# A change to a kernel

A Trainium2 kernel in Tile. Each change is traced through the code before it is run; then its result is given, and at the end why.

## The inputs

From the reference program:

~~~python
kernel_name = 'mk_flamingo_gated_d2_seqx_r2_d0c4ad'
~~~

The reference program's inputs, by name, type and shape:

~~~text
x: float32 [4, 1024, 1024]
ctx_2048: float32 [4, 1024, 1024]
g_xattn: float32 [2]
g_ffn: float32 [2]
L0_ffn_weight: float32 [1024, 1024]
L0_ffn_norm_weight: float32 [1024]
L1_ffn_router_w: float32 [1024, 8]
L1_ffn_Wa: float32 [8, 1024, 128]
L1_ffn_Wb: float32 [8, 128, 1024]
~~~

## The kernel

This version passes the check below. Parts that the changes do not touch are left out, as marked.

~~~python
import math
from contextlib import ExitStack
import concourse.bass as bass
import concourse.tile as tile
from concourse import bass_isa, mybir
from concourse.ap import dram_disjoint_views
from concourse.masks import make_identity, make_upper_triangular
from concourse._compat import with_exitstack
F32 = mybir.dt.float32
BF16 = mybir.dt.bfloat16
I32 = mybir.dt.int32
U32 = mybir.dt.uint32
# ... lines 13 to 16 left out
PSUM = bass.MemoryType.PSUM
DRAM = bass.MemoryType.DRAM
P = 128
D = 1024
NB = D // P
HALF = 512
NE = 8
TOP_K = 2
NC = 2 * NE
ORDERED = {
    mybir.EngineType.PE, mybir.EngineType.DVE, mybir.EngineType.Activation, mybir.EngineType.Pool,
}
W_COL, K_COL, B_COL, XW = D, D + 2, D + 3, D + 4
# ... lines 30 to 38 left out
MAGIC = 1.5 * 2.0**23
# ... lines 40 to 42 left out
def flamingo_kernel(
# ... lines 44 to 48 left out
    g_xattn: bass.AP,
    g_ffn: bass.AP,
    w_t: bass.AP,
    gamma: bass.AP,
    w_router: bass.AP,
    wa: bass.AP,
    wb: bass.AP,
    out: bass.AP,
):
    nc = tc.nc
    B, S, _ = x.shape
    NT = B * S // P
    TPB = S // P
# ... lines 62 to 64 left out
    const = ctx.enter_context(tc.tile_pool(name="const", bufs=1))
    small = ctx.enter_context(tc.tile_pool(name="small", bufs=4))
    dram = ctx.enter_context(tc.tile_pool(name="dram", bufs=1, space=DRAM))
    ident = const.tile([P, P], F32, name="ident")
    make_identity(nc, ident)
# ... lines 70 to 76 left out
    nc.gpsimd.memset(neg_magic, -MAGIC)
# ... lines 78 to 84 left out
    nc.sync.dma_start(gamma_sb, gamma.partition_broadcast(P))
    mean_all = const.tile([P, NT], F32, name="mean_all")
    a_all = const.tile([P, NT], F32, name="a_all")
    amax_all = const.tile([P, NT], F32, name="amax_all")
    w0T = const.tile([P, NB, D], BF16, name="w0T")
    w_scale = const.tile([P, 1], F32, name="w_scale")
    NTOK = NT * P
    LIST = NTOK // P
# ... lines 93 to 98 stand in the diff
    x1_dram = [dram.tile([P, D], F32, name=f"x1_{t}", tag=f"x1_{t}") for t in range(NT)]
    def power(dst, src, exponent):
        nc.gpsimd.tensor_tensor(dst, src, exponent, ALU.pow)
    def mean_var(src, name):
        st = small.tile([P, 2, 6], F32, tag="st", name=f"st_{name}")
        for j in range(2):
            nc.vector.bn_stats(st[:, j, :], src[:, j * HALF : (j + 1) * HALF])
        mv = small.tile([P, 2], F32, tag="mv", name=f"mv_{name}")
        nc.vector.bn_aggr(mv, st.rearrange("p a b -> p (a b)"))
        return mv
    def rsqrt_var(mv, name):
        ve = small.tile([P, 1], F32, tag="ve", name=f"ve_{name}")
        nc.vector.tensor_scalar(ve, mv[:, 1:2], LN_EPS, None, ALU.add)
# ... lines 112 to 114 left out
    def normalize(dst, src, mv, rstd, name, scale=1.0):
        if scale != 1.0:
            k = small.tile([P, 1], F32, tag="lnk", name=f"lnk_{name}")
            nc.vector.tensor_scalar(k, rstd, scale, None, ALU.mult)
        else:
            k = rstd
        nb = small.tile([P, 1], F32, tag="lnb", name=f"lnb_{name}")
        nc.vector.tensor_scalar(nb, mv[:, 0:1], k, -1.0, ALU.mult, ALU.mult)
        nc.scalar.activation(dst, src, AF.Identity, bias=nb, scale=k)
    def cols(k):
        return slice(k * P, (k + 1) * P)
    with ExitStack() as s1:
        w1 = s1.enter_context(tc.tile_pool(name="w1", bufs=2))
        wqp = s1.enter_context(tc.tile_pool(name="wqp", bufs=4))
        ps_t = s1.enter_context(tc.tile_pool(name="ps_t", bufs=2, space=PSUM))
        ps_m = s1.enter_context(tc.tile_pool(name="ps_m", bufs=3, space=PSUM))
# ... lines 131 to 133 left out
        NH = HALF // P
# ... lines 135 to 137 left out
        def total(src, name, mean=None, func=AF.Copy):
            tot = small.tile([P, 1], F32, tag=f"tot{func == AF.Copy}", name=f"tot_{name}")
            if mean is None:
                nc.scalar.activation(junk(), src, func, accum_out=tot)
# ... lines 142 to 144 left out
        class Fp8:
            def scales(self, amax, eps):
# ... lines 147 to 149 left out
                self.up = small.tile([P, NB], F32, tag=f"up{name[0]}", name=f"up_{name}")
# ... lines 151 to 154 left out
                self.down = small.tile([P, NB], F32, tag=f"down{name[0]}", name=f"down_{name}")
# ... lines 156 to 178 left out
        class Media(Fp8):
            def __init__(self, t):
                self.t, self.name = t, f"w{t}"
# ... lines 182 to 184 left out
            def range(self):
                rmax = small.tile([P, NB], F32, tag="rmaxw", name=f"rmax_{self.name}")
                nc.vector.tensor_reduce(
                    rmax, self.c.rearrange("p (b k) -> p b k", k=P), AX.X, ALU.max,
                    apply_absolute_value=True,
                )
                self.amax = small.tile([P, NB], F32, tag="bmax", name=f"bmax_{self.name}")
                nc.gpsimd.partition_all_reduce(self.amax, rmax, P, RED.max)
# ... lines 193 to 195 left out
            def quantize(self):
                self.scales(self.amax, W_EPS)
                self.round(self.c, self.size)
                b, hf, j = self.t // TPB, self.t % TPB // NH, self.t % NH
                if j == 0:
                    wqs[b, hf] = wqp.tile([P, NB, HALF], F32, tag="wq", name=f"wq_{b}_{hf}")
# ... lines 202 to 209 left out
        class Rows(Fp8):
            def __init__(self, t):
                self.t, self.name = t, f"x{t}"
# ... lines 213 to 227 left out
            def normalize(self):
                t = self.t
                nb = small.tile([P, 1], F32, tag="nba", name=f"nb_a{t}")
                nc.vector.tensor_scalar(nb, self.mu, self.rstd, -1.0, ALU.mult, ALU.mult)
                self.h = w1.tile([P, D], F32, tag="h", name=f"h_{t}")
                nc.scalar.activation(self.h, self.x, AF.Identity, bias=nb, scale=self.rstd)
                self.size = w1.tile([P, D], BF16, tag="sizex", name=f"size_{self.name}")
                nc.scalar.activation(self.size, self.x, AF.Abs, bias=nb, scale=self.rstd)
            def range(self):
                self.amax = small.tile([P, NB], F32, tag="amaxx", name=f"amax_{self.name}")
                nc.vector.tensor_reduce(
                    self.amax, self.h.rearrange("p (b k) -> p b k", k=P), AX.X, ALU.max,
                    apply_absolute_value=True,
                )
# ... lines 242 to 247 left out
            def transpose(self):
                self.pt = []
                for g in range(2):
                    pt = ps_t.tile([P, 4, P], F32, tag="pt", name=f"ptx_{self.t}_{g}")
                    for j in range(4):
                        nc.tensor.transpose(pt[:, j, :], self.hd[:, 4 * g + j, :], ident)
                    self.pt.append(pt)
            def take(self):
                self.hT = w1.tile([P, NB, P], F32, tag="hT", name=f"hT_{self.t}")
                for g in range(2):
                    nc.scalar.copy(self.hT[:, 4 * g : 4 * g + 4, :], self.pt[g])
# ... lines 259 to 325 left out
        rows = [Rows(t) for t in range(NT)]
# ... lines 327 to 329 left out
        def step(t):
            near, new, ahead, past = (at(rows, t + i) for i in (1, 2, 3, -1))
# ... lines 332 to 372 left out
            last = t - (NT - TPB)
# ... lines 374 to 389 left out
        with tc.manual_schedule(engines=ORDERED):
# ... lines 391 to 406 left out
            for t in range(1, TPB):
# ... lines 408 to 414 left out
                if t == 2:
                    stats(rows[1])
                elif t == 3:
                    rows[2].load()
                    rows[3].load()
                elif t == 5:
                    rows[1].range()
                    rows[1].quantize()
                    stats(rows[2])
            for t in range(NT):
                step(t)
            rows[NT - 1].residual()
            rows[NT - 1].spread()
            rows[NT - 1].factor()
            rows[NT - 1].extreme()
# ... lines 430 to 437 left out
    aq_all = const.tile([P, NT], F32, name="aq_all")
# ... lines 439 to 442 left out
    before = const.tile([P, P], BF16, name="before")
    make_upper_triangular(nc, before, 1.0, diag=False)
    ones16 = const.tile([P, P], BF16, name="ones16")
    nc.gpsimd.memset(ones16, 1.0)
    unit_i = const.tile([P, NU], I32, name="unit_i")
    nc.gpsimd.iota(unit_i, pattern=[[1, NU]], base=0, channel_multiplier=0)
    unit_f = const.tile([P, NU], F32, name="unit_f")
    nc.vector.tensor_copy(unit_f, unit_i)
    class_f = unit_f[:, 0:NC]
    token = const.tile([P, NT], I32, name="token")
    nc.gpsimd.iota(token, pattern=[[P, NT]], base=0, channel_multiplier=1)
    seen = const.tile([P, NC], BF16, name="seen")
    nc.gpsimd.memset(seen, 0.0)
# ... lines 456 to 468 stand in the diff
    )
    nc.sync.dma_start(list_dram[NROW : NROW + 1, :], nowhere[0:1, 0:P])
    zero = w2.tile([P, XW], F32, tag="u", name="zero", bufs=1)
# ... lines 472 to 478 stand in the diff
        nc.sync.dma_start(xs[t][:, 0:D], x1_dram[t])
    def load_keys(t):
        kvs[t] = w2.tile([P, D], F32, tag="kv", name=f"kv_{t}")
        nc.sync.dma_start(kvs[t], mr[t])
    def load_values(t):
        vTs[t] = w2.tile([P, NB, P], F32, tag="vT", name=f"vT_{t}")
        nc.sync.dma_start(vTs[t].rearrange("p k j -> p (k j)"), vr[t])
    def load_router():
        nc.sync.dma_start(wr_sb, w_router.rearrange("(k p) e -> p k e", p=P))
    def load_expert(e):
        nc.sync.dma_start(wa_sb[:, e, :, :], wa[e].rearrange("(k p) r -> p k r", p=P))
    def halves(hf):
        return slice(hf * HALF, (hf + 1) * HALF)
    class BitLinear:
        def __init__(self, t):
            self.t, self.x = t, xs[t][:, 0:D]
        def scale(self):
            t = self.t
            self.u = w2.tile([P, D], F32, tag="u", name=f"u2_{t}", bufs=1)
            nc.vector.scalar_tensor_tensor(
                self.u, self.x, mean_all[:, t : t + 1], gamma_sb, ALU.subtract, ALU.mult
# ... lines 500 to 505 left out
        def quantize(self):
            nc.vector.tensor_scalar(self.u, self.u, QN, MAGIC, ALU.max, ALU.add)
            self.q = w2.tile([P, D], BF16, tag="q16", name=f"q16_{self.t}", bufs=1)
            nc.scalar.activation(self.q, self.u, AF.Identity, bias=neg_magic)
        def transpose(self):
            self.pt = ps_t.tile([P, NB, P], BF16, tag="pt", name=f"ptq_{self.t}")
            for k in range(NB):
                nc.tensor.transpose(self.pt[:, k, :], self.q[:, k * P : (k + 1) * P], ident16)
            self.qT = w2.tile([P, NB, P], BF16, tag="qT16", name=f"qT16_{self.t}", bufs=1)
            nc.scalar.copy(self.qT, self.pt)
        def product(self, hf):
            cols = halves(hf)
            po = ps_a.tile([P, HALF], F32, tag="acc", name=f"f0_{self.t}_{hf}")
            for k in range(NB):
                nc.tensor.matmul(
                    po, self.qT[:, k, :], w0T[:, k, cols],
                    start=(k == 0), stop=(k == NB - 1),
                )
            self.po = po
        def add(self, hf):
            cols = halves(hf)
            nc.vector.scalar_tensor_tensor(
                self.x[:, cols], self.po, f0_scale, self.x[:, cols], ALU.mult, ALU.add
            )
        def moments(self):
            self.mv = mean_var(self.x, f"c{self.t}")
            self.rstd = rsqrt_var(self.mv, f"c{self.t}")
# ... lines 533 to 538 left out
        def queries(self):
            t = self.t
            qs[t] = w2.tile([P, D], F32, tag="q", name=f"q_{t}")
            nc.scalar.activation(qs[t], self.x, AF.Identity, bias=self.nb, scale=self.k)
    class Softmax:
        def __init__(self, t, mb):
            self.t, self.mb, self.name = t, mb, f"{t}_{mb}"
        def scores(self):
            t, mb, kv = self.t, self.mb, kvs[self.t]
            sc = ps_s.tile([P, D], F32, tag="sc", name=f"sc_{self.name}")
            for nh in range(2):
                nc.tensor.matmul(
                    sc[:, halves(nh)], qs[t][:, mb * P : (mb + 1) * P], kv[:, halves(nh)],
# ... lines 552 to 554 left out
            nc.vector.tensor_reduce(nmax, sc, AX.X, ALU.max, negate=True)
            self.rden = small.tile([P, 1], F32, tag="rden", name=f"rden_{self.name}")
            self.e = w2.tile([P, D], F32, tag="e", name=f"e_{self.name}", bufs=3)
            self.den = small.tile([P, 1], F32, tag="den", name=f"den_{self.name}")
            nc.scalar.activation(self.e, sc, AF.Exp, bias=nmax, accum_out=self.den)
        def total(self):
            nc.vector.reciprocal(self.rden, self.den)
        def weights(self):
            nc.scalar.activation(self.e, self.e, AF.Copy, scale=self.rden)
# ... lines 564 to 576 stand in the diff
                            eT[32 * q : 32 * q + 32, i, :, :],
                            sq[32 * i : 32 * i + 32, q, :, :, :].rearrange(
                                "a k j b -> a k (j b)"
                            ),
                        )
                eTs[t, hf] = eT
    sqs, eTs, avs = {}, {}, {}
    def attend(t, hf, piece):
        if piece == 0:
            avs[t] = ps_v.tile([P, HALF], F32, tag="av", name=f"av_{t}_{hf}")
        eT, po = eTs[t, hf], avs[t]
        for k in (2 * piece, 2 * piece + 1):
            nc.tensor.matmul(
                po.rearrange("p (j i b) -> p j i b", j=4, i=4),
                vTs[t][:, k, :],
                eT[:, :, k, :].rearrange("p i (j b) -> p j i b", j=4),
                start=(k == 0), stop=(k == NB - 1),
            )
    def attended(t, hf):
        cols, x = halves(hf), xs[t]
        nc.vector.scalar_tensor_tensor(
            x[:, cols], avs[t], tg_x1, x[:, cols], ALU.mult, ALU.add
        )
    class Route:
        def __init__(self, t):
            self.t, self.x = t, xs[t]
        def moments(self):
            t = self.t
            self.mv = mean_var(self.x, f"d{t}")
            ve = small.tile([P, 1], F32, tag="ve", name=f"ve_d{t}")
            nc.vector.tensor_scalar(ve, self.mv[:, 1:2], LN_EPS, None, ALU.add)
            self.rstd = self.x[:, K_COL : K_COL + 1]
            power(self.rstd, ve, neg_half)
            self.nrm = small.tile([P, 1], F32, tag="nrm", name=f"nrm_{t}")
            nc.gpsimd.tensor_scalar(
                self.nrm, self.mv[:, 1:2], self.rstd, self.rstd, ALU.mult, ALU.mult
            )
            power(self.nrm, self.nrm, half_c)
            nc.gpsimd.tensor_scalar(
                self.nrm, self.nrm, math.sqrt(D), NORM_EPS, ALU.mult, ALU.max
            )
        def normalize(self):
            t = self.t
            nb = self.x[:, B_COL : B_COL + 1]
            nc.vector.tensor_scalar(nb, self.mv[:, 0:1], self.rstd, -1.0, ALU.mult, ALU.mult)
            self.h = w2.tile([P, D], F32, tag="h", name=f"hm_{t}", bufs=1)
            nc.scalar.activation(
                self.h, self.x[:, 0:D], AF.Identity, bias=nb, scale=self.rstd
            )
        def transpose(self, g):
            if g == 0:
                self.hT = w2.tile([P, NB, P], F32, tag="mT", name=f"hmT_{self.t}", bufs=1)
            self.pt = ps_t.tile([P, 4, P], F32, tag="pt", name=f"pt_hmT_{self.t}_{g}")
            for j in range(4):
                k = 4 * g + j
                nc.tensor.transpose(
                    self.pt[:, j, :], self.h[:, k * P : (k + 1) * P], ident
                )
        def take(self, g):
            nc.scalar.copy(self.hT[:, 4 * g : 4 * g + 4, :], self.pt)
        def logits(self):
            self.pr = ps_a.tile([P, NE], F32, tag="acc", name=f"pr_{self.t}")
            for k in range(NB):
                nc.tensor.matmul(
                    self.pr, self.hT[:, k, :], wr_sb[:, k, :],
                    start=(k == 0), stop=(k == NB - 1),
                )
        def softmax(self):
            t = self.t
            nc.vector.reciprocal(self.nrm, self.nrm)
            lg = small.tile([P, NE], F32, tag="lg", name=f"lg_{t}")
            nc.vector.tensor_scalar(lg, self.pr, self.nrm, None, ALU.mult)
            lmax = small.tile([P, 1], F32, tag="lmax", name=f"lmax_{t}")
            nc.vector.tensor_reduce(lmax, lg, AX.X, ALU.max, negate=True)
            self.pe = small.tile([P, NE], F32, tag="pe", name=f"pe_{t}")
            self.den = small.tile([P, 1], F32, tag="rsum", name=f"rsum_{t}")
            nc.scalar.activation(self.pe, lg, AF.Exp, bias=lmax, accum_out=self.den)
        def choose(self):
# ... lines 655 to 659 left out
            idx = small.tile([P, 8], U32, tag="idx", name=f"idx_{t}")
            nc.vector.max_index(idx, top, pe)
            idf = small.tile([P, TOP_K], F32, tag="idf", name=f"idf_{t}")
            nc.vector.tensor_copy(idf, idx[:, 0:TOP_K])
            wsum = small.tile([P, 1], F32, tag="wsum", name=f"wsum_{t}")
            nc.vector.tensor_tensor(wsum, top[:, 0:1], top[:, 1:2], ALU.add)
# ... lines 666 to 668 left out
            nc.vector.tensor_scalar(rw[:, 2:3], top[:, 0:1], wsum, tg_f1, ALU.mult, ALU.mult)
            i0, i1 = idf[:, 0:1], idf[:, 1:2]
            rise = small.tile([P, 2], F32, tag="rise", name=f"rise_{t}")
            nc.gpsimd.tensor_scalar(rise[:, 0:1], i0, i1, None, ALU.is_lt)
            nc.gpsimd.tensor_scalar(rise[:, 1:2], i0, i1, None, ALU.is_gt)
            kept = small.tile([P, 2], F32, tag="kept", name=f"kept_{t}")
            nc.gpsimd.tensor_scalar(kept, rw[:, 0:2], rise[:, 0:1], None, ALU.mult)
# ... lines 676 to 682 stand in the diff
            nc.gpsimd.tensor_scalar(self.cls[:, 1:2], i0, i1, float(NE), ALU.max, ALU.add)
        def classify(self):
            self.oh = small.tile([P, NC], BF16, tag="oh", name=f"oh_{self.t}")
            for i in range(TOP_K):
                part = slice(i * NE, (i + 1) * NE)
                nc.vector.tensor_scalar(
                    self.oh[:, part], class_f[:, part], self.cls[:, i : i + 1], None,
                    ALU.is_equal,
                )
        def count(self):
            self.pk = ps_t.tile([P, NC], F32, tag="pt", name=f"pk_{self.t}")
            nc.tensor.matmul(self.pk, ones16, seen, start=True, stop=False)
            nc.tensor.matmul(self.pk, before, self.oh, start=False, stop=True)
        def enlist(self):
            t = self.t
            ahead = small.tile([P, NC], F32, tag="ahead", name=f"ahead_{t}")
            nc.vector.tensor_tensor(ahead, self.pk, self.oh, ALU.mult)
            nc.vector.tensor_tensor(seen, seen, self.oh, ALU.add)
            rank = small.tile([P, TOP_K], F32, tag="rank", name=f"rank_{t}")
            nc.vector.tensor_reduce(
                rank, ahead.rearrange("p (i e) -> p i e", i=TOP_K), AX.X, ALU.add
            )
            self.slot = small.tile([P, TOP_K], I32, tag="slot", name=f"slot_{t}")
            nc.vector.scalar_tensor_tensor(
                self.slot, self.cls, float(NTOK), rank, ALU.mult, ALU.add
            )
        def send(self):
# ... lines 710 to 716 stand in the diff
                )
    def step(t, mb, before):
        now = Softmax(t, mb) if 0 <= t < NT else None
        lin, lin2 = lins.get(t + 1), lins.get(t + 2)
        done = t - 1 if 0 < t <= NT else None
        route, listed = routes.get(t - 2), routes.get(t - 3)
        if route and mb == 3:
            route.transpose(0)
            route.take(0)
        if now:
            now.scores()
        if before:
            before.turn()
        if now:
            now.total()
            now.weights()
        if mb == 0:
            if listed:
                listed.count()
            if route:
                attended(t - 2, 1)
                route.moments()
        elif mb == 1:
            if lin:
                lin.product(1)
            if route:
                route.normalize()
            if listed:
                listed.enlist()
            if lin2:
                lin2.scale()
        elif mb == 2:
            if listed:
                listed.send()
            if lin:
                lin.add(1)
            if lin2:
                lin2.clip()
        elif mb == 3:
            if route:
                route.transpose(1)
                route.take(1)
            if lin:
                lin.moments()
        elif mb == 4:
            if done is not None:
                attended(done, 0)
            if lin2:
                lin2.quantize()
        elif mb == 5:
# ... lines 767 to 769 left out
            if route:
                route.softmax()
        elif mb == 6:
            if route:
                route.choose()
        elif mb == 7:
            if route:
                route.classify()
            if lin2:
                lin2.add(0)
        if done is not None:
            attend(done, mb // 4, mb % 4)
            if mb == 7:
                routes[done] = Route(done)
        if mb == 4 and route:
            route.logits()
        elif mb == 5 and lin2:
            lin2.transpose()
        elif mb == 6 and lin2:
            lin2.product(0)
        if mb == 0 and 0 <= t < NT:
            load_values(t)
        if mb == 2 and t + 3 < NT:
            load_rows(t + 3)
            lins[t + 3] = BitLinear(t + 3)
        if mb == 3 and 0 <= t + 1 < NT:
            load_keys(t + 1)
        if mb == 4 and t == 0:
            load_router()
# ... lines 799 to 942 stand in the diff
                )
# ... lines 944 to 987 stand in the diff
]
_OUTS = [((4, 1024, 1024), "float32")]
def kernel(**inputs):
    import numpy as _np
    import concourse.bacc as _bacc
    import concourse.tile as _tile
    from concourse import mybir as _mybir
# ... lines 995 to 1001 left out
    for name in _INS:
        a = _np.ascontiguousarray(inputs[name])
        arrays[f"in_{name}_dram"] = a
        args.append(
            nc.dram_tensor(
                f"in_{name}_dram", a.shape, _mybir.dt.from_np(a.dtype), kind="ExternalInput"
            ).ap()
        )
    for i, (shape, dtype) in enumerate(_OUTS):
        dt = _mybir.dt.from_np(_np.dtype(dtype))
        args.append(nc.dram_tensor(f"out_{i}_dram", shape, dt, kind="ExternalOutput").ap())
# ... lines 1013 to 1016 left out
~~~

## The check

Each version is built for the chip and then run in the instruction-level simulator with its race detector on. The run must end, and the outputs must be finite and agree with the reference within bounds. A version can fail by a data race, a semaphore race, a deadlock, NaN or inf, wrong values, a read of memory that it has not written, or a refusal by the build. The simulator fills memory that was never written with NaN and refuses most reads of bytes that still belong to an earlier tile. Tile gives a tile its slot at its first write; tiles of one tag take their slots in the order in which the code first writes them, while other ready work may be reordered; a deadlock over slots is found when the kernel is built.

## Change 1, to the kernel above

~~~diff
--- before.py
+++ after.py
@@ -93,6 +93,9 @@
     NROW = NC * LIST
     NS = (NTOK + (NE - 1) * (P - 1)) // P
     NU = 2 * NS
+    LATE = 3
+    EARLY = 12
+    assert EARLY <= ((NT - LATE) * P - (NE - 1) * (P - 1)) // P
     x3_dram = dram.tile([NTOK + 1, XW], F32, name="x3")
     x4_dram = dram.tile([NTOK + 1, D], F32, name="x4")
     list_dram = dram.tile([NROW + 1, P], I32, name="lists")
@@ -456,13 +459,15 @@
     wts = ctx.enter_context(tc.tile_pool(name="wts", bufs=1))
     wa_sb = wts.tile([P, NE, NB, P], F32, name="wa_sb")
     wr_sb = wts.tile([P, NB, NE], F32, name="wr_sb")
-    s2 = ExitStack()
-    w2 = s2.enter_context(tc.tile_pool(name="w2", bufs=2))
-    ps_s = s2.enter_context(tc.tile_pool(name="ps_s", bufs=2, space=PSUM))
-    ps_t = s2.enter_context(tc.tile_pool(name="ps_t2", bufs=1, space=PSUM))
-    ps_v = s2.enter_context(tc.tile_pool(name="ps_v", bufs=2, space=PSUM))
-    ps_a = s2.enter_context(tc.tile_pool(name="ps_a", bufs=1, space=PSUM))
-    nowhere = w2.tile([P, NROW], I32, tag="sq", name="nowhere")
+    eT_wb = wts.tile([P, 2, NE // 2 * D], F32, name="eT_wb")
+    eT_all = eT_wb.rearrange("p h (i k j) -> p h i k j", i=4, k=NB)
+    wb_sb = eT_wb.rearrange("p h (e d) -> p (h e) d", d=D)
+    w2 = ctx.enter_context(tc.tile_pool(name="w2", bufs=2))
+    ps_s = ctx.enter_context(tc.tile_pool(name="ps_s", bufs=2, space=PSUM))
+    ps_t = ctx.enter_context(tc.tile_pool(name="ps_t2", bufs=1, space=PSUM))
+    ps_v = ctx.enter_context(tc.tile_pool(name="ps_v", bufs=2, space=PSUM))
+    ps_a = ctx.enter_context(tc.tile_pool(name="ps_a", bufs=1, space=PSUM))
+    nowhere = w2.tile([P, NROW], I32, tag="kv", name="nowhere")
     nc.gpsimd.memset(nowhere, NTOK)
     nc.sync.dma_start(
         list_dram[0:NROW, :].rearrange("(p a) b -> p (a b)", p=P), nowhere
@@ -472,7 +477,10 @@
     nc.gpsimd.memset(zero, 0.0)
     nc.sync.dma_start(x3_dram[NTOK : NTOK + 1, :], zero[0:1, :])
     nc.sync.dma_start(x4_dram[NTOK : NTOK + 1, :], zero[0:1, 0:D])
-    lists = dram_disjoint_views(list_dram, TOP_K)
+    lists = dram_disjoint_views(list_dram, 2 * TOP_K)
+    x3_parts = dram_disjoint_views(x3_dram, 2)
+    def late(t):
+        return int(t >= NT - LATE)
     xs, kvs, qs, vTs = {}, {}, {}, {}
     def load_rows(t):
         xs[t] = w2.tile([P, XW], F32, tag="x", name=f"y_{t}", bufs=6)
@@ -564,13 +572,16 @@
         def turn(self):
             t, hf, j = self.t, self.mb // 4, self.mb % 4
             if j == 0:
-                sqs[t] = w2.tile([P, 4, NB, 4, 32], F32, tag="sq", name=f"sq_{t}_{hf}")
+                sq = w2.tile([P, 4, XW], F32, tag="sq", name=f"sq_{t}_{hf}")
+                sqs[t] = sq.rearrange("p i m -> p (i m)")[:, 0 : 4 * D].rearrange(
+                    "p (q k j b) -> p q k j b", q=4, k=NB, j=4
+                )
             sq = sqs[t]
             nc.vector.transpose(
                 sq[:, :, :, j, :], self.e.rearrange("p (k q a) -> p q k a", k=NB, q=4)
             )
             if j == 3:
-                eT = w2.tile([P, 4, NB, P], F32, tag="eT", name=f"eT_{t}_{hf}")
+                eT = eT_all[:, hf]
                 for i in range(4):
                     for q in range(4):
                         nc.sync.dma_start(
@@ -676,7 +687,7 @@
             moved = small.tile([P, 2], F32, tag="moved", name=f"moved_{t}")
             nc.gpsimd.tensor_scalar(moved, rw[:, 1:3], rise[:, 1:2], None, ALU.mult)
             nc.gpsimd.tensor_tensor(self.x[:, W_COL : W_COL + 2], kept, moved, ALU.add)
-            nc.sync.dma_start(x3_dram[t * P : (t + 1) * P, :], self.x)
+            nc.sync.dma_start(x3_parts[late(t)][t * P : (t + 1) * P, :], self.x)
             self.cls = small.tile([P, TOP_K], F32, tag="cls", name=f"cls_{t}")
             low = self.cls[:, 0:1]
             nc.gpsimd.tensor_scalar(low, i0, i1, None, ALU.min)
@@ -710,7 +721,7 @@
             t = self.t
             for i in range(TOP_K):
                 nc.gpsimd.indirect_dma_start(
-                    lists[i].rearrange("r c -> (r c)").unsqueeze(1),
+                    lists[2 * late(t) + i].rearrange("r c -> (r c)").unsqueeze(1),
                     bass.IndirectOffsetOnAxis(ap=self.slot[:, i : i + 1], axis=0),
                     token[:, t : t + 1],
                     None,
@@ -799,144 +810,184 @@
         elif mb == 4 and 0 < t <= NE:
             load_expert(t - 1)
         return now
-    lins, now, routes = {}, None, {}
-    load_rows(0)
-    lins[0] = BitLinear(0)
-    with tc.manual_schedule(engines=ORDERED):
-        for t in range(-2, NT + 3):
-            for mb in range(NB):
-                now = step(t, mb, now)
-    s2.close()
-    plan = ctx.enter_context(tc.tile_pool(name="plan", bufs=1))
-    wb_sb = plan.tile([P, NE, D], F32, name="wb_sb")
-    for e in range(NE):
-        nc.sync.dma_start(wb_sb[:, e, :], wb[e])
-    idx = plan.tile([P, NU], I32, name="idx")
-    experts = plan.tile([1, NU], I32, name="experts")
-    with ExitStack() as s3:
-        p3 = s3.enter_context(tc.tile_pool(name="p3", bufs=1))
-        ps_p = s3.enter_context(tc.tile_pool(name="ps_p", bufs=1, space=PSUM))
-        def column(name, n=1, dtype=F32, rows=NC):
-            return p3.tile([rows, n], dtype, name=name)
-        upto = column("upto", NC, BF16)
-        make_upper_triangular(nc, upto, 1.0, diag=True)
-        nc.gpsimd.memset(upto[0:NE, NE:NC], 0.0)
-        row_i = column("row_i", dtype=I32, rows=NU)
-        nc.gpsimd.iota(row_i, pattern=[[1, 1]], base=0, channel_multiplier=1)
-        row_f = column("row_f", rows=NU)
-        nc.vector.tensor_copy(row_f, row_i)
-        kind_i, expert_i = column("kind_i", dtype=I32), column("expert_i", dtype=I32)
-        nc.vector.tensor_scalar(kind_i, row_i[0:NC, :], 3, None, ALU.arith_shift_right)
-        nc.vector.tensor_scalar(expert_i, row_i[0:NC, :], NE - 1, None, ALU.bitwise_and)
-        kind = column("kind")
-        nc.vector.tensor_copy(kind, kind_i)
-        vals = column("vals", 3)
-        nc.vector.tensor_copy(vals[:, 1:2], expert_i)
-        nc.vector.memset(vals[:, 2:3], 1.0)
-        count = ps_p.tile([NC, 1], F32, name="count")
-        nc.tensor.matmul(count, seen, ones16[:, 0:1], start=True, stop=True)
-        units = column("units")
-        nc.vector.tensor_scalar(
-            units, count, 1.0 / P, (P - 1) / (2.0 * P), ALU.mult, ALU.add
-        )
-        nc.vector.tensor_scalar(units, units, MAGIC, MAGIC, ALU.add, ALU.subtract)
-        units16 = column("units16", dtype=BF16)
-        nc.vector.tensor_copy(units16, units)
-        ends_ps = ps_p.tile([NC, 1], F32, name="ends_ps")
-        nc.tensor.matmul(ends_ps, upto, units16, start=True, stop=True)
-        ends = column("ends")
-        nc.vector.scalar_tensor_tensor(ends, kind, float(NS), ends_ps, ALU.mult, ALU.add)
-        starts = column("starts")
-        nc.vector.tensor_tensor(starts, ends, units, ALU.subtract)
-        nc.vector.tensor_scalar(
-            vals[:, 0:1], row_f[0:NC, :], float(LIST), starts, ALU.mult, ALU.subtract
-        )
-        of = column("of", NU)
-        nc.vector.tensor_scalar(of, unit_f[0:NC, :], starts, None, ALU.is_ge)
-        nc.vector.scalar_tensor_tensor(
-            of, unit_f[0:NC, :], ends, of, ALU.is_lt, ALU.mult
-        )
-        er = ps_p.tile([1, NU], F32, name="er")
-        nc.tensor.matmul(er, vals[:, 1:2], of, start=True, stop=True)
-        nc.vector.tensor_copy(experts, er)
-        got = ps_p.tile([NU, 3], F32, name="got")
-        nc.tensor.matmul(got, of, vals, start=True, stop=True)
-        rest = column("rest", rows=NU)
-        nc.vector.tensor_scalar(rest, row_f, float(NROW), None, ALU.subtract)
-        base = column("base", rows=NU)
-        nc.vector.tensor_copy(base, got[:, 0:1])
-        rows_f = column("rows_f", rows=NU)
-        nc.vector.scalar_tensor_tensor(rows_f, got[:, 2:3], rest, base, ALU.mult, ALU.add)
-        rows = column("rows", dtype=I32, rows=NU)
-        nc.vector.tensor_scalar(rows, rows_f, float(NROW), None, ALU.add)
-        lists_i = column("lists_i", P, I32, rows=NU)
-        nc.gpsimd.indirect_dma_start(
-            lists_i, None, list_dram[:, :], bass.IndirectOffsetOnAxis(ap=rows[:, :1], axis=0)
-        )
-        lists_f = column("lists_f", P, rows=NU)
-        nc.vector.tensor_copy(lists_f, lists_i)
-        pl = ps_p.tile([P, NU], F32, name="pl")
-        nc.tensor.transpose(pl, lists_f, ident[0:NU, 0:NU])
-        nc.vector.tensor_copy(idx, pl)
-    w3 = ctx.enter_context(tc.tile_pool(name="w3", bufs=2))
-    ps_d = ctx.enter_context(tc.tile_pool(name="ps_d", bufs=2, space=PSUM))
-    ps_t3 = ctx.enter_context(tc.tile_pool(name="ps_t3", bufs=2, space=PSUM))
-    ps_u = ctx.enter_context(tc.tile_pool(name="ps_u", bufs=2, space=PSUM))
+    plans = ctx.enter_context(tc.tile_pool(name="plans", bufs=1))
+    upto = plans.tile([NC, NC], BF16, name="upto")
+    make_upper_triangular(nc, upto, 1.0, diag=True)
+    nc.gpsimd.memset(upto[0:NE, NE:NC], 0.0)
+    row_i = plans.tile([P, 1], I32, name="row_i")
+    nc.gpsimd.iota(row_i, pattern=[[1, 1]], base=0, channel_multiplier=1)
+    row_f = plans.tile([P, 1], F32, name="row_f")
+    nc.vector.tensor_copy(row_f, row_i)
+    kind = plans.tile([NC, 1], F32, name="kind")
+    nc.vector.tensor_scalar(kind, row_f[0:NC, :], float(NE), None, ALU.is_ge)
+    ecol = plans.tile([NC, 1], F32, name="ecol")
+    nc.vector.scalar_tensor_tensor(
+        ecol, kind, -float(NE), row_f[0:NC, :], ALU.mult, ALU.add
+    )
+    expert = plans.tile([NC, P], F32, name="expert")
+    nc.gpsimd.memset(expert, 0.0)
+    nc.vector.tensor_scalar(expert, expert, ecol, None, ALU.add)
+    class Plan:
+        def __init__(self, name, n, classes, earlier=None):
+            self.name, self.n, self.nc, self.earlier = name, n, classes, earlier
+            self.idx = self.tile("idx", P, n, I32)
+            self.experts = self.tile("experts", 1, n, I32)
+        def tile(self, name, rows, cols=1, dtype=F32):
+            return plans.tile([rows, cols], dtype, name=f"{name}_{self.name}")
+        def measure(self):
+            n, e = self.nc, self.earlier
+            count = ps_a.tile([n, 1], F32, tag="acc", name=f"count_{self.name}")
+            nc.tensor.matmul(count, seen[:, 0:n], ones16[:, 0:1], start=True, stop=True)
+            half = (P - 1) / (2.0 * P)
+            u = self.tile("units", n)
+            nc.vector.tensor_scalar(u, count, 1.0 / P, half if e else -half, ALU.mult, ALU.add)
+            nc.vector.tensor_scalar(u, u, MAGIC, MAGIC, ALU.add, ALU.subtract)
+            if e:
+                nc.vector.tensor_tensor(u[0 : e.nc, :], u[0 : e.nc, :], e.taken, ALU.subtract)
+            self.units = u
+            self.units16 = self.tile("units16", n, dtype=BF16)
+            nc.vector.tensor_copy(self.units16, u)
+        def place(self):
+            n, e = self.nc, self.earlier
+            ends_ps = ps_a.tile([n, 1], F32, tag="acc", name=f"ends_ps_{self.name}")
+            nc.tensor.matmul(ends_ps, upto[0:n, 0:n], self.units16, start=True, stop=True)
+            ends, starts = self.tile("ends", n), self.tile("starts", n)
+            nc.vector.scalar_tensor_tensor(
+                ends, kind[0:n, :], float(NS - EARLY), ends_ps, ALU.mult, ALU.add
+            )
+            nc.vector.tensor_tensor(starts, ends, self.units, ALU.subtract)
+            self.vals = self.tile("vals", n, 2)
+            nc.vector.memset(self.vals[:, 1:2], 1.0)
+            nc.vector.tensor_scalar(
+                self.vals[:, 0:1], row_f[0:n, :], float(LIST), starts, ALU.mult, ALU.subtract
+            )
+            if e:
+                nc.vector.tensor_tensor(
+                    self.vals[0 : e.nc, 0:1], self.vals[0 : e.nc, 0:1], e.taken, ALU.add
+                )
+            self.of = self.tile("of", n, self.n)
+            nc.vector.tensor_scalar(self.of, unit_f[0:n, 0 : self.n], starts, None, ALU.is_ge)
+            nc.vector.scalar_tensor_tensor(
+                self.of, unit_f[0:n, 0 : self.n], ends, self.of, ALU.is_lt, ALU.mult
+            )
+            if not e:
+                first = self.tile("first", n)
+                nc.vector.tensor_scalar(first, starts, float(self.n), None, ALU.min)
+                self.taken = self.tile("taken", n)
+                nc.vector.tensor_scalar(
+                    self.taken, ends, float(self.n), first, ALU.min, ALU.subtract
+                )
+        def find(self):
+            n, m = self.nc, self.n
+            er = ps_a.tile([P, m], F32, tag="acc", name=f"er_{self.name}")
+            nc.tensor.matmul(er, expert[0:n, :], self.of, start=True, stop=True)
+            nc.vector.tensor_copy(self.experts, er[0:1, :])
+            if not self.earlier:
+                self.wrow = self.tile("wrow", P, m, I32)
+                nc.vector.tensor_scalar(self.wrow, er, float(P), row_f, ALU.mult, ALU.add)
+            got = ps_a.tile([m, 2], F32, tag="acc", name=f"got_{self.name}")
+            nc.tensor.matmul(got, self.of, self.vals, start=True, stop=True)
+            rest, base = self.tile("rest", m), self.tile("base", m)
+            nc.vector.tensor_scalar(rest, row_f[0:m, :], float(NROW), None, ALU.subtract)
+            nc.vector.tensor_copy(base, got[:, 0:1])
+            rows_f = self.tile("rows_f", m)
+            nc.vector.scalar_tensor_tensor(rows_f, got[:, 1:2], rest, base, ALU.mult, ALU.add)
+            rows = self.tile("rows", m, dtype=I32)
+            nc.vector.tensor_scalar(rows, rows_f, float(NROW), None, ALU.add)
+            self.lists = self.tile("lists_i", m, P, I32)
+            src = list_dram if self.earlier else lists[0]
+            nc.gpsimd.indirect_dma_start(
+                self.lists, None, src[:, :], bass.IndirectOffsetOnAxis(ap=rows[:, :1], axis=0)
+            )
+        def list(self):
+            m = self.n
+            lists_f = self.tile("lists_f", m, P)
+            nc.vector.tensor_copy(lists_f, self.lists)
+            pl = ps_t.tile([P, m], F32, tag="pt", name=f"pl_{self.name}")
+            nc.tensor.transpose(pl, lists_f, ident[0:m, 0:m])
+            nc.vector.tensor_copy(self.idx, pl)
+    early = Plan("early", EARLY, NE)
+    rest = Plan("rest", NU - EARLY, NC, early)
     out_rows = out.rearrange("b s d -> (b s) d")
+    wb_rows = wb.rearrange("e r d -> (e r) d")
     sums = dram_disjoint_views(x4_dram, NS) + dram_disjoint_views(out_rows, NS)
+    arena = {}
     class Unit:
         def __init__(self, s):
             self.s, self.i = s, s // NS
+            self.plan, self.j = (early, s) if s < EARLY else (rest, s - EARLY)
         def spots(self):
-            return bass.IndirectOffsetOnAxis(ap=idx[:, self.s : self.s + 1], axis=0)
+            return bass.IndirectOffsetOnAxis(ap=self.plan.idx[:, self.j : self.j + 1], axis=0)
         def gather(self):
-            self.x = w3.tile([P, XW], F32, tag="xg", name=f"xg_{self.s}", bufs=12)
-            nc.gpsimd.indirect_dma_start(self.x, None, x3_dram[:, :], self.spots())
+            j = self.j % 10
+            if self.plan is early or j < 6:
+                self.x = w2.tile([P, XW], F32, tag="x", name=f"xg_{self.s}", bufs=6)
+            else:
+                self.x = arena["x"][:, j - 6, :]
+            src = x3_parts[0][0 : (NT - LATE) * P] if self.plan is early else x3_dram
+            nc.gpsimd.indirect_dma_start(self.x, None, src[:, :], self.spots())
             self.to = self.x[:, 0:D]
         def resume(self):
             if self.i:
-                self.to = w3.tile([P, D], F32, tag="to", name=f"to_{self.s}", bufs=3)
+                tag = ("vT", "vT", "mT")[self.s % 3]
+                bufs = 1 if tag == "mT" else 2
+                self.to = w2.tile([P, D], F32, tag=tag, name=f"to_{self.s}", bufs=bufs)
                 nc.gpsimd.indirect_dma_start(self.to, None, x4_dram[:, :], self.spots())
         def normalize(self):
-            self.h = w3.tile([P, D], F32, tag="hg", name=f"hg_{self.s}", bufs=3)
+            self.h = w2.tile([P, D], F32, tag="kv", name=f"hg_{self.s}")
             nc.scalar.activation(
                 self.h, self.x[:, 0:D], AF.Identity,
                 bias=self.x[:, B_COL : B_COL + 1], scale=self.x[:, K_COL : K_COL + 1],
             )
         def transpose(self):
             s = self.s
-            self.hT = w3.tile([P, NB, P], F32, tag="hgT", name=f"hgT_{s}")
-            for g in range(2):
-                pt = ps_t3.tile([P, 4, P], F32, tag="pt", name=f"pt_hg_{s}_{g}")
+            self.hT = w2.tile([P, NB, P], F32, tag="q", name=f"hgT_{s}")
+            if self.plan is early:
+                pt = ps_s.tile([P, NB, P], F32, tag="sc", name=f"pt_hg_{s}")
+                pts = [pt[:, 0:4, :], pt[:, 4:8, :]]
+            else:
+                pts = [
+                    pool.tile([P, 4, P], F32, tag=tag, name=f"pt_hg_{s}_{tag}")
+                    for pool, tag in ((ps_t, "pt"), (ps_a, "acc"))
+                ]
+            for g, pt in enumerate(pts):
                 for j in range(4):
                     k = 4 * g + j
                     nc.tensor.transpose(pt[:, j, :], self.h[:, k * P : (k + 1) * P], ident)
                 nc.scalar.copy(self.hT[:, 4 * g : 4 * g + 4, :], pt)
         def choose(self):
-            s = self.s
-            self.e = nc.vector.value_load(experts[0:1, s : s + 1], min_val=0, max_val=NE - 1)
-            self.wa = w3.tile([P, NB, P], F32, tag="wag", name=f"wag_{s}")
+            j = self.j
+            self.e = nc.vector.value_load(
+                self.plan.experts[0:1, j : j + 1], min_val=0, max_val=NE - 1
+            )
+            self.wa = arena["w"][:, self.s % 2, 0:D].rearrange("p (k r) -> p k r", k=NB)
             nc.vector.tensor_copy(
-                self.wa.rearrange("p k r -> p (k r)"),
+                arena["w"][:, self.s % 2, 0:D],
                 wa_sb[:, bass.ds(self.e, 1), :, :].rearrange("p o k r -> p (o k r)"),
             )
+            self.wb = arena["w"][:, 2 + self.s % 2, 0:D]
         def fetch(self):
-            self.wb = w3.tile([P, D], F32, tag="wbg", name=f"wbg_{self.s}")
-            nc.vector.tensor_copy(
-                self.wb, wb_sb[:, bass.ds(self.e, 1), :].rearrange("p o d -> p (o d)")
-            )
+            if self.plan is early:
+                nc.gpsimd.indirect_dma_start(
+                    self.wb, None, wb_rows,
+                    bass.IndirectOffsetOnAxis(ap=early.wrow[:, self.j : self.j + 1], axis=0),
+                )
+            else:
+                nc.vector.tensor_copy(
+                    self.wb, wb_sb[:, bass.ds(self.e, 1), :].rearrange("p o d -> p (o d)")
+                )
         def down(self):
             s = self.s
-            po = ps_d.tile([P, P], F32, tag="dn", name=f"dn_{s}")
+            po = ps_v.tile([P, P], F32, tag="av", name=f"dn_{s}")
             for k in range(NB):
                 nc.tensor.matmul(
                     po, self.wa[:, k, :], self.hT[:, k, :],
                     start=(k == 0), stop=(k == NB - 1),
                 )
-            self.yT = w3.tile([P, P], F32, tag="ygT", name=f"ygT_{s}")
+            self.yT = w2.tile([P, P], F32, tag="yT", name=f"ygT_{s}")
             nc.scalar.copy(self.yT, po)
         def up(self):
-            po = ps_u.tile([P, D], F32, tag="up", name=f"up_{self.s}")
+            po = ps_s.tile([P, D], F32, tag="sc", name=f"up_{self.s}")
             for hf in range(2):
                 nc.tensor.matmul(
                     po[:, halves(hf)], self.yT, self.wb[:, halves(hf)], start=True, stop=True
@@ -944,44 +995,129 @@
             self.po = po
         def finish(self):
             s, i = self.s, self.i
-            o = w3.tile([P, D], F32, tag="og", name=f"og_{s}", bufs=3)
+            o = w2.tile([P, D], F32, tag="e", name=f"og_{s}", bufs=3)
             nc.vector.scalar_tensor_tensor(
                 o, self.po, self.x[:, W_COL + i : W_COL + i + 1], self.to, ALU.mult, ALU.add
             )
             nc.gpsimd.indirect_dma_start(
-                sums[s], self.spots(), o, None,
-                bounds_check=NTOK - 1, oob_is_err=False,
+                sums[s], self.spots(), o, None, bounds_check=NTOK - 1, oob_is_err=False,
             )
     us = [Unit(s) for s in range(NU)]
-    AHEAD = 10
+    def nothing():
+        pass
+    def tail(before):
+        t = NT - 1
+        last = routes[t - 1]
+        before.turn()
+        arena["w"] = w2.tile([P, 4, XW], F32, tag="sq", name="arena_w")
+        attended(t - 1, 1)
+        last.moments()
+        attend(t, 0, 0)
+        attend(t, 0, 1)
+        last.normalize()
+        us[2].gather()
+        attend(t, 0, 2)
+        last.transpose(0)
+        last.take(0)
+        attend(t, 0, 3)
+        last.transpose(1)
+        last.take(1)
+        attended(t, 0)
+        arena["x"] = w2.tile([P, 4, XW], F32, tag="sq", name="arena_x")
+        attend(t, 1, 0)
+        last.logits()
+        us[0].normalize()
+        us[1].normalize()
+        attend(t, 1, 1)
+        last.softmax()
+        us[0].choose()
+        us[1].choose()
+        us[0].fetch()
+        attend(t, 1, 2)
+        last.choose()
+        attend(t, 1, 3)
+        last.classify()
+        attended(t, 1)
+        for e in range(NE):
+            nc.sync.dma_start(wb_sb[:, e, :], wb[e])
+        routes[t] = Route(t)
+        routes[t].moments()
+        us[0].transpose()
+        last.count()
+        last.enlist()
+        last.send()
+        us[1].transpose()
+        us[0].down()
+        routes[t].normalize()
+        us[2].normalize()
+    def hooks(s):
+        h = [nothing] * 4
+        r = routes[NT - 1]
+        if s == 0:
+            h[3] = lambda: (r.transpose(0), r.take(0))
+        elif s == 1:
+            h[1] = lambda: (r.transpose(1), r.take(1))
+            h[3] = r.logits
+        elif s == 2:
+            h[0] = r.softmax
+            h[1] = r.choose
+            h[3] = r.classify
+        elif s == 3:
+            h[1] = lambda: (r.count(), r.enlist(), r.send())
+            h[2] = rest.measure
+        elif s == 4:
+            h[1] = rest.place
+            h[3] = rest.find
+        elif s == 6:
+            h[1] = rest.list
+        return h
+    lins, now, routes = {}, None, {}
+    load_rows(0)
+    lins[0] = BitLinear(0)
     with tc.manual_schedule(engines=ORDERED):
-        for u in us[0:AHEAD]:
-            u.gather()
-        for u in us[0:3]:
-            u.normalize()
-        for u in us[0:2]:
-            u.choose()
-            u.transpose()
-        us[0].down()
-        us[0].fetch()
+        for t in range(-2, NT):
+            for mb in range(NB):
+                if t == NT - 1 and mb == 4:
+                    early.find()
+                now = step(t, mb, now)
+                if t == NT - 1:
+                    if mb == 2:
+                        early.measure()
+                    elif mb == 3:
+                        early.place()
+                    elif mb == 6:
+                        early.list()
+                        us[0].gather()
+                        us[1].gather()
+        tail(now)
+        done = 3
         for s, u in enumerate(us):
-            if s + AHEAD < NU:
-                us[s + AHEAD].gather()
+            begin, first, second, end = hooks(s)
+            begin()
+            ahead = s + 4 if s < EARLY else min(s + 9, done + 2)
+            for a in us[done : ahead]:
+                a.gather()
+            done = max(done, min(ahead, NU))
+            if s + 1 < NU and us[s + 1].plan is early:
+                us[s + 1].fetch()
             if s + 1 < NU and s != NS - 1:
                 us[s + 1].resume()
             if s == NS:
                 u.resume()
             if s + 1 < NU:
                 us[s + 1].down()
+            first()
             if s + 2 < NU:
                 us[s + 2].choose()
                 us[s + 2].transpose()
+            second()
             if s + 3 < NU:
                 us[s + 3].normalize()
-            if s + 1 < NU:
+            if s + 1 < NU and us[s + 1].plan is rest:
                 us[s + 1].fetch()
             u.up()
             u.finish()
+            end()
 _INS = [
     "x", "ctx_2048", "ctx_2048_t", "g_xattn", "g_ffn", "L0_ffn_weight_t", "L0_ffn_norm_weight",
     "L1_ffn_router_w", "L1_ffn_Wa", "L1_ffn_Wb",
~~~

### Trace

1. Hunks in order.
 - Constants LATE=3 and EARLY=12, plus an assert.
 - s2 goes. w2 and its PSUM pools stay open, and eT moves into the fixed tile `eT_wb`, which later also holds wb. `nowhere` moves to tag "kv".
 - Four list views instead of two, two x3 views, and `late(t)`.
 - `turn` uses a wider "sq" tile and `eT_all[:, hf]`.
 - The x3 store and the list scatter choose a view by `late(t)`.
 - The main loop moves to the end and stops at t = NT-1. The planning block becomes class `Plan`, with `early` and `rest`. Units draw on w2 tags and two arenas. `tail` and `hooks` replace the steps t = 32 to 34.

2. Numbers. `out` is 4 x 1024 x 1024, so NT=32, NTOK=4096, LIST=32, NROW=512. NS=(4096+889)//128=38 and NU=76. The assert compares 12 with (3712-889)//128=22 and holds.

3. PSUM: "sc" is 4 KiB with two buffers, so 4 banks. ps_t2 takes 1, ps_v 2, ps_a 1. The sum is 8, as the Trainium skill gives per partition. Each transpose or matmul output stays inside a 2 KiB bank, because `up` writes the halves separately.

4. SBUF: w2 in bytes is x 24768, kv 8192, vT 8192, sq 32896, u 4128, q16 2048, qT16 2048, q 8192, e 12288, h 4096, mT 4096, yT 1024, together 111968. The tile `eT_wb` replaces two eT buffers of equal size. wts is 65792 and w0T with gamma 20480. Some const and small tiles are left out, so the total cannot be formed. The net growth over the old phase is about 5 KiB (plans, yT, sq padding). A refusal for space stays a modest risk.

5. Does `early` count the right tokens? `early.measure()` follows step(31,2). In step(31,1) `listed = routes.get(28)` runs `enlist`, so `seen` holds tiles 0 to 28, which is 29 = NT-LATE. With -half, a count 128k+r gives k + r/128 - 127/256, which rounds to k for r from 0 to 127: a floor. Only full rows are taken, so later scatters write other rows of `list_dram`. Its read through `lists[0]` follows tile 28's `send` at step(31,2).

6. Does `rest` continue from there? It uses ceilings less `e.taken` = min(ends,12) - min(starts,12). `vals` gains taken, so rows resume after the early ones. The second kind is offset by NS-EARLY=26, which is s=38 = NS. The index algebra agrees. A missing unit gives got=0 and row 512, the `nowhere` row.

7. Tag "x" has six slots. xg_0 to xg_4 can follow y_26 to y_30. Could xg_5, gathered at s=2 before `first()` runs `r.choose`, wait on y_31, which a later Pool instruction still writes? By then units 0 and 1 have issued `finish`, so two slots other than y_31's become free; the slot comes from the free pool. Live tiles are y_31 and xg_2 to xg_5, five in six slots. No cycle follows.

8. Arenas: `arena["x"]` holds j%10 = 6 to 9. Unit s+8 is gathered at trip s, and its predecessor in the slot is unit s-2, already finished in program order. Among nine consecutive units of `rest` at most six use tag "x". `arena["w"]` alternates on s%2; `choose` for s+2 comes after `down` of s+1, so unit s's copy has been read already. For wb, `fetch` of s+1 writes the other parity from the one `up` of s reads.

9. `eT_all` has one buffer per half. attend(t-1, 0) ends at step(t,3), and the turn that writes half 0 of t comes in step(t,4). Half 1 is read up to step(t,7) and rewritten in step(t+1,0). The wb loads come after `attend(t, 1, 3)`. Program order gives each as a plain write-after-read.

10. Every removed step must have a replacement. The old loop ran to `NT + 3`, so t = 32, 33, 34 did route and listing work for the last tiles:
 - t=32: route 30; listed = routes.get(29): `listed.count()` at mb 0, `enlist` at mb 1, `send` at mb 2.
 - t=33: route 31; listed 30.
 - t=34: listed 31.

 The new loop is `for t in range(-2, NT)`, last t=31. There `route = routes.get(29)` and `listed = routes.get(28)`. Tile 29 reaches `choose` at mb 6 and `route.classify()` at mb 7, so its x3 rows are stored and `oh` is built, but count, enlist and send are still owed.

11. Who pays them? In `tail`, t=31 and `last = routes[t - 1]`, which is routes[30], created in step(31,7) where done=30. Its calls `last.count()`, `last.enlist()`, `last.send()` serve tile 30. `hooks` has `r = routes[NT - 1]`, and s==3 runs `r.count(), r.enlist(), r.send()` for tile 31. Neither names routes[29]. Could left-out lines 767 to 769 do it? They sit under `elif mb == 5`, before tile 29's `choose` at mb 6 writes `cls` and its `classify` at mb 7, so they cannot enlist it. Tile 29 is never listed.

12. Consequence. `seen` ends with 31 tiles, so the ranks of tiles 30 and 31 stay dense and every list row remains consistent; the plan simply omits tokens 3712 to 3839. No `idx` column names them. `finish` scatters into `sums[s]`, views of x4 and `out`, by `spots()` only, and the printed lines hold no other write to `out`. Those 128 rows of `out` stay unwritten. x4's matching rows are unwritten too but are never gathered, since the same tokens are absent from the second kind's lists. No kernel instruction reads the missing rows; the fault meets the check in the output itself, which the simulator filled with NaN.

13. Remaining places. `er` and `got` share the one "acc" slot, but er's copies (and early's `wrow`) precede `got` in code. wrow = expert*128 + partition matches wb's "(e r)" rows. `resume` reads x4 from s=38 on, after all first-kind `finish` calls: trip 37 skips it and trip 38 does it first. No stall appears here.

14. Weighing: the omission of tile 29 occurs on every schedule and leaves 128 output rows never written, so non-finite outputs are expected. Finite wrong values would come instead only if the output buffer started with numbers. A space refusal or a slot deadlock would be met earlier, but the printed lines show neither. The forecast is NaN in the output.

Verdict before the run: it produces NaN or inf (chance of passing: 4 in 100).

### Result

The version produced NaN or inf.

~~~text
output 0 (4, 1024, 1024): relative error nan (under 2e-2 is asked for); farthest at (3, 640, 0): nan for -1.1188119649887085; 131072 of 4194304 elements are not finite
~~~

## Trying a fix

Steps 10 to 12 found this fault. The message's (3, 640, 0) is flat row 3 * 1024 + 640 = 3712 = 29 * 128, and 131072 elements are 128 rows of 1024, exactly tile 29, for which `tail` and `hooks` never call `count`, `enlist` and `send`.

~~~diff
--- before.py
+++ after.py
@@ -1011,4 +1011,5 @@
         before.turn()
         arena["w"] = w2.tile([P, 4, XW], F32, tag="sq", name="arena_w")
+        routes[t - 2].count()
         attended(t - 1, 1)
         last.moments()
@@ -1016,4 +1017,6 @@
         attend(t, 0, 1)
         last.normalize()
+        routes[t - 2].enlist()
+        routes[t - 2].send()
         us[2].gather()
         attend(t, 0, 2)
~~~

Tile 29 is classified in step(31,7), so its one-hot is ready, and it is enlisted after `early.measure()` and before tile 30. The early plan stays at 29 tiles and `rest` counts all 32. Its `pk` takes the single "pt" slot after `pl_early` is copied and leaves it before `last.transpose(0)`, so no slot cycle appears. `late(29)` is 1, so its scatter uses the late views. A hidden value error remains a small risk. Chance of passing: 91 in 100.

The patched version passed the check.

The passing run confirms that tile 29's listing was the only fault that the check met, and that the added `count`, `enlist` and `send` bring no slot deadlock or race in the simulator; the patched version was not run on a chip. This cures the fault and gives up no part of the change. The two edits were run together, so neither is proven alone. The printed lines show no other place to mend.

## Why change 1 failed

The deciding rule comes from the code and the check's statement: every tile must pass `count`, `enlist` and `send` before `rest` is planned, because `finish` writes output rows only at listed tokens, and the simulator fills memory that was never written with NaN. Before the change, `range(-2, NT + 3)` protected this by running every stage for the last tiles.

On a chip the code would likewise leave these 128 rows without a result; the values found there would be whatever the buffer held (not run).

The trace in hindsight. Steps 10 to 12 decided it and hold: they matched the removed trips 32 to 34 against their replacements. Recounted, the bounds 38 and 22, the 111968 bytes of w2 and the eight PSUM banks hold too.

Step 4 left the space total open because some const and small tiles are not printed; the result settles that the build accepted it. Step 7's slot doubt is settled too, since the simulator reached an output, and the patched version passed with tile 29's work added. Step 11 met the left-out lines 767 to 769 by their place at mb 5, before tile 29's `choose` and `classify`, so the finding does not rest on a guess. Step 14 left open finite values against NaN; the message shows NaN.

To carry over. When a pipelined loop is shortened and its drain is written by hand, list for each removed trip every stage of every tile still in flight and find the one call that replaces it.
